# A change to a kernel

A Trainium2 kernel in raw Bass for eight cores. Each change is traced through the code before it is run; then its result is given, and at the end why.

## The inputs

The reference program's inputs, by name, type and shape, before any split over the cores:

~~~text
dense_ctx: float32 [1024, 16]
ids: int32 [1024, 32]
tbl_0: float32 [125000, 64]
tbl_1: float32 [1000, 64]
tbl_2: float32 [125000, 64]
tbl_3: float32 [12500, 64]
tbl_4: float32 [125000, 64]
tbl_5: float32 [12500, 64]
tbl_6: float32 [1250, 64]
tbl_7: float32 [1000, 64]
tbl_8: float32 [12500, 64]
tbl_9: float32 [1000, 64]
tbl_10: float32 [12500, 64]
tbl_11: float32 [1000, 64]
tbl_12: float32 [12500, 64]
tbl_13: float32 [1250, 64]
tbl_14: float32 [1250, 64]
tbl_15: float32 [12500, 64]
tbl_16: float32 [12500, 64]
tbl_17: float32 [1000, 64]
tbl_18: float32 [12500, 64]
tbl_19: float32 [1250, 64]
tbl_20: float32 [1250, 64]
tbl_21: float32 [1000, 64]
tbl_22: float32 [1250, 64]
tbl_23: float32 [1250, 64]
tbl_24: float32 [1250, 64]
tbl_25: float32 [1250, 64]
tbl_26: float32 [1000, 64]
tbl_27: float32 [1000, 64]
tbl_28: float32 [1000, 64]
tbl_29: float32 [1000, 64]
tbl_30: float32 [1000, 64]
tbl_31: float32 [1000, 64]
W_top1: float32 [512, 512]
b_top1: float32 [512]
W_top2: float32 [512, 256]
b_top2: float32 [256]
W_top3: float32 [256, 1]
L0_rec_W: float32 [496, 64, 64]
~~~

## The kernel

This version passes the check below.

~~~python
from contextlib import ExitStack
import concourse.bass as bass
from concourse import mybir
FP32 = mybir.dt.float32
INT32 = mybir.dt.int32
ALU = mybir.AluOpType
ACT = mybir.ActivationFunctionType
AXIS = mybir.AxisListType
CORES = 8
BATCH, FIELDS, DIM, DENSE = 1024, 32, 64, 16
HID1, HID2 = 512, 256
PART = 128
ROWS = BATCH // CORES
PAIRS = FIELDS * (FIELDS - 1) // 2
FEATURES = PAIRS + DENSE
KT = FEATURES // PART
O1 = HID1 // PART
BANK = 512
BANK_PAIRS = BANK // DIM
STEP_PAIRS = 2 * BANK_PAIRS
assert ROWS == PART and FEATURES == KT * PART
RING = 3
PROD_RING = 6
ACT_SHARE = 5
ACT_SHARE_ALONE = 7
W_CHUNK = 8
FOLD_FROM = 22
WARM_UP = 20
SUM_LAG = 2
W_AHEAD = 2
TURN_BANKS = 2
GATHER_BOUND = 6
TURN_AHEAD = 2
Z_LAG = 6
def pair_row(i, j):
    return i * (2 * FIELDS - i - 1) // 2 + j - i - 1
def plan():
    halves, steps = ([], []), []
    for i in reversed(range(FIELDS - 1)):
        ends = list(range(i + 1, FIELDS, STEP_PAIRS)) + [FIELDS]
        if i == 0:
            ends.insert(-1, ends[-2] + BANK_PAIRS)
        for j, end in zip(ends, ends[1:]):
            chunks = []
            for c in range(j, end, BANK_PAIRS):
                half = 1 if i == 0 and j == ends[-3] else i % 2
                count = min(BANK_PAIRS, end - c)
                chunks.append((half, len(halves[half]), count))
                halves[half].extend(pair_row(i, c + k) for k in range(count))
            steps.append((i, j, end - j, chunks))
    assert len(halves[0]) == len(halves[1]) == PAIRS // 2
    return halves, steps
HALVES, STEPS = plan()
HALF_PAIRS = PAIRS // 2
NSTEPS = len(STEPS)
def first_step(i):
    return next(s for s, step in enumerate(STEPS) if step[0] == i)
def last_step_of_tile(k):
    return max(s for s, (i, j, n, _) in enumerate(STEPS)
               if pair_row(i, j) < PART * (k + 1) and pair_row(i, j) + n > PART * k)
def act_pairs(s):
    return STEPS[s][2] * (ACT_SHARE if folds(s) else ACT_SHARE_ALONE) // STEP_PAIRS
def folds(s):
    return FOLD_FROM <= s < NSTEPS - 2
def w_loads():
    loads = []
    for at in range(0, HALF_PAIRS, W_CHUNK):
        end = min(at + W_CHUNK, HALF_PAIRS)
        need = min(s for s, step in enumerate(STEPS) for _, first, count in step[3]
                   if first < end and first + count > at)
        loads.append((need, "w", at, end))
    return sorted(loads) + [(NSTEPS, "w1", k, k + 1) for k in reversed(range(KT))]
W_LOADS = w_loads()
def load_of(what, place):
    return next(n for n, (_, kind, first, end) in enumerate(W_LOADS) if kind == what and first <= place < end)
def transposes():
    uses = []
    for m in reversed(range(FIELDS // 2)):
        if m == FIELDS // 2 - 1:
            at = 0
        elif m >= FIELDS // 2 - GATHER_BOUND:
            at = first_step(2 * m + 1)
        else:
            at = first_step(2 * m + 1) - TURN_AHEAD
        uses.append((at, "x", m))
    uses += [(last_step_of_tile(k) + Z_LAG, "z", k) for k in range(1, KT)]
    uses.append((NSTEPS, "z", 0))
    return sorted(uses, key=lambda u: u[0])
TRANSPOSES = transposes()
FIELD_USE = {m: u for u, (_, what, m) in enumerate(TRANSPOSES) if what == "x"}
TILE_USE = {k: u for u, (_, what, k) in enumerate(TRANSPOSES) if what == "z"}
def build(nc, ids, dense, tables, W, W_top1, b_top1, W_top2, b_top2, W_top3, y):
    with ExitStack() as ctx:
        def sb(name, shape, dt=FP32):
            return ctx.enter_context(nc.sbuf_tensor(name, shape, dt))
        def ps(name, shape):
            return ctx.enter_context(nc.psum_tensor(name, shape, FP32))
        def sem(name):
            return ctx.enter_context(nc.semaphore(name))
        ids_sb = sb("ids_sb", [PART, FIELDS], INT32)
        rows = sb("rows", [PART, FIELDS, DIM])
        x_stat = sb("x_stat", [PART, FIELDS + 1, ROWS])
        w = sb("w", [PART, HALF_PAIRS * DIM])
        prod = sb("prod", [PART, PROD_RING, STEP_PAIRS, DIM])
        z = sb("z", [PART, FEATURES])
        zT = sb("zT", [PART, KT, ROWS])
        h1T = sb("h1T", [PART, O1, ROWS])
        w1 = sb("w1", [PART, KT, HID1])
        w2 = sb("w2", [PART, O1, HID2])
        w3_all = sb("w3_all", [PART, HID2])
        b1 = sb("b1", [PART, O1])
        b2_row = sb("b2_row", [1, HID2])
        ones = sb("ones", [1, ROWS])
        ident = sb("ident", [PART, PART])
        y_terms = sb("y_terms", [PART, HID2])
        y_sb = sb("y_sb", [PART, 1])
        left = ps("left", [PART, RING, STEP_PAIRS, DIM])
        turned = ps("turned", [PART, TURN_BANKS, BANK // ROWS, ROWS])
        h1_slot, h2_slot = NSTEPS % RING, (NSTEPS + 1) % RING
        h1_acc = left[:, h1_slot, :, :].rearrange("p (h n) e -> p h (n e)", h=2)
        h2_acc = left[:, h2_slot, 0:HID2 // DIM, :].rearrange("p n e -> p (n e)")
        ids_in = sem("ids_in")
        fields_in = [sem(f"fields_in{m}") for m in range(FIELDS // 2)]
        loads_in = [sem(f"loads_in{n}") for n in range(len(W_LOADS))]
        dense_in, b1_in, b2_in, w3_in = sem("dense_in"), sem("b1_in"), sem("b2_in"), sem("w3_in")
        w2_in, folded = sem("w2_in"), sem("folded")
        ident_zeroed, ident_made = sem("ident_zeroed"), sem("ident_made")
        x_zeroed, ones_made = sem("x_zeroed"), sem("ones_made")
        turned_ready, turned_copied = sem("turned_ready"), sem("turned_copied")
        left_ready, prod_ready = sem("left_ready"), sem("prod_ready")
        act_summed, dve_summed = sem("act_summed"), sem("dve_summed")
        h1_ready, h1_relu, h2_ready = sem("h1_ready"), sem("h1_relu"), sem("h2_ready")
        y_ready, y_out = sem("y_ready"), sem("y_out")
        ACT_STEPS = [s for s in range(NSTEPS) if act_pairs(s)]
        def act_sums(s):
            return sum(t <= s for t in ACT_STEPS)
        block = ctx.enter_context(nc.Block())
        @block.sync
        def _(sp):
            sp.dma_start(ids_sb[:, :], ids).then_inc(ids_in, 16)
            for n, (_, what, first, end) in enumerate(W_LOADS):
                if n >= W_AHEAD:
                    sp.wait_ge(loads_in[n - W_AHEAD], 16)
                if what == "w":
                    cols = slice(DIM * first, DIM * end)
                    sp.dma_start(w[:, cols], W[:, cols]).then_inc(loads_in[n], 16)
                else:
                    sp.dma_start(w1[:, first, :], W_top1[PART * first:PART * end, :]).then_inc(loads_in[n], 16)
            sp.dma_start(w2[:, :, :], W_top2.rearrange("(k p) n -> p k n", p=PART)).then_inc(w2_in, 16)
            sp.wait_ge(y_ready, 1)
            sp.dma_start(y, y_sb[:, :]).then_inc(y_out, 16)
            sp.wait_ge(y_out, 16)
        @block.gpsimd
        def _(pool):
            nc.gpsimd.memset(ident[:, :], 0.0).then_inc(ident_zeroed, 1)
            pool.wait_ge(ident_zeroed, 1)
            nc.gpsimd.affine_select(out=ident[:, :], in_=ident[:, :], compare_op=ALU.not_equal, fill=1.0,
                                    base=0, pattern=[[-1, PART]], channel_multiplier=1).then_inc(ident_made, 1)
            pool.wait_ge(ids_in, 16)
            for f in reversed(range(FIELDS)):
                nc.gpsimd.indirect_dma_start(
                    rows[:, f, :], None, tables[f][:, :],
                    bass.IndirectOffsetOnAxis(ap=ids_sb[:, f:f + 1], axis=0),
                ).then_inc(fields_in[f // 2], 16)
            for m in range(FIELDS // 2):
                pool.wait_ge(fields_in[m], 32)
            for s in range(NSTEPS):
                if folds(s):
                    pool.wait_ge(prod_ready, s + 1)
                    terms = prod[:, s % PROD_RING, act_pairs(s):STEPS[s][2], :]
                    nc.gpsimd.tensor_tensor(terms[:, :, 0:DIM // 2], terms[:, :, 0:DIM // 2],
                                            terms[:, :, DIM // 2:DIM], ALU.add).then_inc(folded, 1)
        @block.tensor
        def _(pe):
            def free_bank(u):
                if u >= TURN_BANKS:
                    pe.wait_ge(turned_copied, u - TURN_BANKS + 1)
            def turn_fields(m, u):
                pe.wait_ge(fields_in[m], 32)
                free_bank(u)
                nc.tensor.transpose(turned[:, u % TURN_BANKS, 0, :],
                                    rows[:, 2 * m:2 * m + 2, :].rearrange("p f d -> p (f d)"),
                                    ident[:, :]).then_inc(turned_ready, 1)
            def turn_tile(k, u):
                s = last_step_of_tile(k)
                pe.wait_ge(act_summed, act_sums(s))
                pe.wait_ge(dve_summed, s + 1)
                if k == KT - 1:
                    pe.wait_ge(dense_in, 16)
                free_bank(u)
                nc.tensor.transpose(turned[:, u % TURN_BANKS, 0, :], z[:, PART * k:PART * k + PART], ident[:, :]).then_inc(turned_ready, 1)
            def add_tile(k):
                pe.wait_ge(turned_copied, TILE_USE[k] + 1)
                pe.wait_ge(loads_in[load_of("w1", k)], 16)
                for o in range(O1):
                    at = ROWS * (o % 2)
                    last = nc.tensor.matmul(h1_acc[:, o // 2, at:at + ROWS], w1[:, k, PART * o:PART * o + PART],
                                            zT[:, k, :], start=(k == KT - 1 and o % 2 == 0), stop=(k == 0), skip_group_check=True)
                    if k == 0 and o % 2:
                        last.then_inc(h1_ready, 1)
            pe.wait_ge(ident_made, 1)
            loads_seen = set()
            for _ in range(WARM_UP):
                nc.tensor.matmul(left[:, 0, 0:2, :].rearrange("p n e -> p (n e)"), ident[:, :], ident[:, :],
                                 start=True, stop=True)
            pe.wait_ge(x_zeroed, 1)
            for s, (i, j, pairs, chunks) in enumerate(STEPS):
                if s >= RING:
                    pe.wait_ge(prod_ready, s - RING + 1)
                for u, (at, what, which) in enumerate(TRANSPOSES):
                    if at == s:
                        (turn_fields if what == "x" else turn_tile)(which, u)
                if s == first_step(i):
                    pe.wait_ge(turned_copied, FIELD_USE[i // 2] + 1)
                for c, (half, first, count) in enumerate(chunks):
                    for n in sorted({load_of("w", first), load_of("w", first + count - 1)} - loads_seen):
                        pe.wait_ge(loads_in[n], 16)
                        loads_seen.add(n)
                    last = nc.tensor.matmul(
                        left[:, s % RING, BANK_PAIRS * c:BANK_PAIRS * c + count, :].rearrange("p n e -> p (n e)"),
                        x_stat[:, i if half == i % 2 else FIELDS, :], w[:, DIM * first:DIM * (first + count)],
                        start=True, stop=True)
                last.then_inc(left_ready, 1)
            pe.wait_ge(prod_ready, NSTEPS - RING + 1)
            for k in reversed(range(1, KT)):
                add_tile(k)
            turn_tile(0, TILE_USE[0])
            pe.wait_ge(ones_made, 1)
            pe.wait_ge(b2_in, 16)
            pe.wait_ge(prod_ready, NSTEPS - RING + 2)
            nc.tensor.matmul(h2_acc, ones[:, :], b2_row[:, :], start=True, stop=False)
            add_tile(0)
            pe.wait_ge(w2_in, 16)
            for k in range(O1):
                pe.wait_ge(h1_relu, k + 1)
                last = nc.tensor.matmul(h2_acc, h1T[:, k, :], w2[:, k, :], start=False, stop=(k == O1 - 1))
            last.then_inc(h2_ready, 1)
        @block.vector
        def _(dve):
            nc.vector.memset(ones[:, :], 1.0).then_inc(ones_made, 1)
            nc.vector.memset(x_stat[:, :, :], 0.0).then_inc(x_zeroed, 1)
            def sum_rest(s):
                i, j, pairs, _ = STEPS[s]
                a = act_pairs(s)
                dve.wait_ge(prod_ready, s + 1)
                col = pair_row(i, j)
                if folds(s):
                    dve.wait_ge(folded, s - FOLD_FROM + 1)
                nc.vector.tensor_reduce(z[:, col + a:col + pairs],
                                        prod[:, s % PROD_RING, a:pairs, 0:DIM // 2 if folds(s) else DIM],
                                        AXIS.X, ALU.add).then_inc(dve_summed, 1)
            for s, (i, j, pairs, chunks) in enumerate(STEPS):
                dve.wait_ge(left_ready, s + 1)
                if s >= PROD_RING:
                    dve.wait_ge(dve_summed, s - PROD_RING + 1)
                    if act_sums(s - PROD_RING):
                        dve.wait_ge(act_summed, act_sums(s - PROD_RING))
                nc.vector.tensor_tensor(prod[:, s % PROD_RING, 0:pairs, :], left[:, s % RING, 0:pairs, :],
                                        rows[:, j:j + pairs, :], ALU.mult).then_inc(prod_ready, 1)
                if s >= SUM_LAG:
                    sum_rest(s - SUM_LAG)
            for s in range(NSTEPS - SUM_LAG, NSTEPS):
                sum_rest(s)
            dve.wait_ge(w3_in, 16)
            dve.wait_ge(h2_ready, 1)
            nc.vector.scalar_tensor_tensor(y_terms[:, :], h2_acc, 0.0, w3_all[:, :], ALU.max, ALU.mult,
                                           accum_out=y_sb[:, :]).then_inc(y_ready, 1)
        @block.scalar
        def _(act):
            act.dma_start(b1[:, :], b_top1).then_inc(b1_in, 16)
            act.dma_start(z[:, PAIRS:FEATURES], dense).then_inc(dense_in, 16)
            act.dma_start(b2_row[:, :], b_top2.rearrange("(a n) -> a n", a=1)).then_inc(b2_in, 16)
            act.dma_start(w3_all[:, :], W_top3.rearrange("n a -> a n").broadcast_to([PART, HID2])).then_inc(w3_in, 16)
            def copy_turned(u):
                at, what, which = TRANSPOSES[u]
                act.wait_ge(turned_ready, u + 1)
                if what == "z":
                    nc.scalar.copy(zT[:, which, :], turned[:, u % TURN_BANKS, 0, :]).then_inc(turned_copied, 1)
                    return
                even, odd = slice(0, DIM), slice(DIM, PART)
                copies = [(even, 2 * which, even)]
                if which < FIELDS // 2 - 1:
                    copies.append((odd, 2 * which + 1, odd))
                if which == 0:
                    copies.append((odd, FIELDS, even))
                for to, place, source in copies:
                    last = nc.scalar.copy(x_stat[to, place, :], turned[source, u % TURN_BANKS, 0, :])
                last.then_inc(turned_copied, 1)
            def sum_first(s):
                i, j, pairs, _ = STEPS[s]
                act.wait_ge(prod_ready, s + 1)
                col = pair_row(i, j)
                for k in range(act_pairs(s)):
                    terms = prod[:, s % PROD_RING, k, :]
                    last = nc.scalar.activation(terms, terms, ACT.Copy, accum_out=z[:, col + k:col + k + 1])
                last.then_inc(act_summed, 1)
            done = 0
            for s in range(NSTEPS):
                while done < len(TRANSPOSES) and TRANSPOSES[done][0] <= s + 2 and TRANSPOSES[done][0] < NSTEPS:
                    copy_turned(done)
                    done += 1
                if act_pairs(s):
                    sum_first(s)
            copy_turned(TILE_USE[0])
            act.wait_ge(b1_in, 16)
            for o in range(O1):
                if o % 2 == 0:
                    act.wait_ge(h1_ready, o // 2 + 1)
                at = ROWS * (o % 2)
                nc.scalar.activation(h1T[:, o, :], h1_acc[:, o // 2, at:at + ROWS], ACT.Relu,
                                     bias=b1[:, o:o + 1]).then_inc(h1_relu, 1)
def kernel(**inputs):
    import numpy as np
    import concourse.bacc as bacc
    from concourse.bass_utils import run_bass_kernel_spmd
    nc = bacc.Bacc("TRN2", target_bir_lowering=False, num_devices=CORES)
    W = np.asarray(inputs["L0_rec_W"])
    weights = {"W": np.ascontiguousarray(np.concatenate(
        [W[half].transpose(1, 0, 2).reshape(DIM, HALF_PAIRS * DIM) for half in HALVES]))}
    weights["b_top1"] = np.ascontiguousarray(np.asarray(inputs["b_top1"]).reshape(O1, PART).T)
    for name in [f"tbl_{f}" for f in range(FIELDS)] + ["W_top1", "W_top2", "b_top2", "W_top3"]:
        weights[name] = np.ascontiguousarray(inputs[name])
    batch = {name: np.asarray(inputs[name]) for name in ("ids", "dense_ctx")}
    in_maps = [{**{f"in_{n}": a for n, a in weights.items()},
                **{f"in_{n}": np.ascontiguousarray(a[ROWS * c:ROWS * (c + 1)]) for n, a in batch.items()}}
               for c in range(CORES)]
    ap = {name: nc.dram_tensor(name, a.shape, mybir.dt.from_np(a.dtype), kind="ExternalInput").ap()
          for name, a in in_maps[0].items()}
    y = nc.dram_tensor("out_y", (ROWS, 1), FP32, kind="ExternalOutput").ap()
    build(nc, ap["in_ids"], ap["in_dense_ctx"], [ap[f"in_tbl_{f}"] for f in range(FIELDS)], ap["in_W"],
          ap["in_W_top1"], ap["in_b_top1"], ap["in_W_top2"], ap["in_b_top2"], ap["in_W_top3"], y)
    r = run_bass_kernel_spmd(nc, in_maps, core_ids=list(range(CORES)))
    return np.concatenate([r.results[c]["out_y"] for c in range(CORES)])
~~~

## The check

Each version is built for the chip and then run in the instruction-level simulator with its race detector on. The run must end, and the outputs must be finite and agree with the reference within bounds. A version can fail by a data race, a semaphore race, a deadlock, NaN or inf, wrong values, a read of memory that it has not written, or a refusal by the build. The simulator fills memory that was never written with NaN and refuses most reads of bytes that still belong to an earlier tile.

## Change 1, to the kernel above

~~~diff
--- before.py
+++ after.py
@@ -15,75 +15,90 @@
 FEATURES = PAIRS + DENSE
 KT = FEATURES // PART
 O1 = HID1 // PART
+O2 = HID2 // PART
 BANK = 512
 BANK_PAIRS = BANK // DIM
-STEP_PAIRS = 2 * BANK_PAIRS
+BLOCKS = FIELDS // 2
 assert ROWS == PART and FEATURES == KT * PART
 RING = 3
-PROD_RING = 6
-ACT_SHARE = 5
-ACT_SHARE_ALONE = 7
-W_CHUNK = 8
-FOLD_FROM = 22
+PROD_RING = 8
 WARM_UP = 20
-SUM_LAG = 2
-W_AHEAD = 2
+MOVED_BLOCK = 8
+FOLD_BLOCK = 4
+ACT_SHARE = {False: 3, True: 3}
+SUM_LAG = {False: 1, True: 3}
+W_FIRST, W_CHUNK = (6, 14, 22, 22), 23
 TURN_BANKS = 2
 GATHER_BOUND = 6
 TURN_AHEAD = 2
 Z_LAG = 6
 def pair_row(i, j):
     return i * (2 * FIELDS - i - 1) // 2 + j - i - 1
+class Step:
+    def __init__(self, block, j, count, pieces, banks, fields):
+        self.block, self.j, self.count, self.pieces, self.banks, self.fields = block, j, count, pieces, banks, fields
+        self.near = fields is not None
+        self.fold = not self.near and block <= FOLD_BLOCK and not (block == 0 and j + 2 * BANK_PAIRS > FIELDS)
+        self.act = count if self.near else min(count, ACT_SHARE[self.fold] if count > 2 else count // 2)
+        self.places = []
+    def column(self, bank, k):
+        if self.near:
+            i = self.fields[k] - 1
+            return pair_row(i, i + 1)
+        return pair_row(2 * self.block + bank, self.j) + k
+    def columns(self):
+        return [self.column(b, k) for b in range(self.banks) for k in range(self.count)]
+def near_step(block, blocks):
+    fields = [2 * m + 1 for m in sorted(blocks)]
+    return Step(block, None, len(fields), [(0, 0, f - 1, f, 1) for f in fields], 1, fields)
 def plan():
-    halves, steps = ([], []), []
-    for i in reversed(range(FIELDS - 1)):
-        ends = list(range(i + 1, FIELDS, STEP_PAIRS)) + [FIELDS]
-        if i == 0:
-            ends.insert(-1, ends[-2] + BANK_PAIRS)
-        for j, end in zip(ends, ends[1:]):
-            chunks = []
-            for c in range(j, end, BANK_PAIRS):
-                half = 1 if i == 0 and j == ends[-3] else i % 2
-                count = min(BANK_PAIRS, end - c)
-                chunks.append((half, len(halves[half]), count))
-                halves[half].extend(pair_row(i, c + k) for k in range(count))
-            steps.append((i, j, end - j, chunks))
+    steps = []
+    for m in reversed(range(BLOCKS)):
+        if m == 0:
+            steps.append(near_step(0, (0, 1)))
+        for n, j in enumerate(range(2 * m + 2, FIELDS, BANK_PAIRS)):
+            count = min(BANK_PAIRS, FIELDS - j)
+            half = 1 if m == MOVED_BLOCK and n == 0 else 0
+            steps.append(Step(m, j, count, [(0, half, 2 * m, j, count), (1, 1, 2 * m + 1, j, count)], 2, None))
+        if m == MOVED_BLOCK:
+            steps.append(near_step(m, range(MOVED_BLOCK, BLOCKS)))
+        if m == 2:
+            steps.append(near_step(m, range(2, MOVED_BLOCK)))
+    halves = ([], [])
+    for step in steps:
+        for bank, half, i, j, count in step.pieces:
+            step.places.append(len(halves[half]))
+            halves[half].extend(pair_row(i, j + k) for k in range(count))
     assert len(halves[0]) == len(halves[1]) == PAIRS // 2
+    assert sorted(halves[0] + halves[1]) == list(range(PAIRS))
     return halves, steps
 HALVES, STEPS = plan()
 HALF_PAIRS = PAIRS // 2
 NSTEPS = len(STEPS)
-def first_step(i):
-    return next(s for s, step in enumerate(STEPS) if step[0] == i)
+FOLDS = [s for s, step in enumerate(STEPS) if step.fold]
+DVE_SUMS = [s for s, step in enumerate(STEPS) if step.act < step.count]
+def first_step(m):
+    return next(s for s, step in enumerate(STEPS) if step.block == m)
 def last_step_of_tile(k):
-    return max(s for s, (i, j, n, _) in enumerate(STEPS)
-               if pair_row(i, j) < PART * (k + 1) and pair_row(i, j) + n > PART * k)
-def act_pairs(s):
-    return STEPS[s][2] * (ACT_SHARE if folds(s) else ACT_SHARE_ALONE) // STEP_PAIRS
-def folds(s):
-    return FOLD_FROM <= s < NSTEPS - 2
+    return max(s for s, step in enumerate(STEPS) if any(PART * k <= c < PART * (k + 1) for c in step.columns()))
 def w_loads():
-    loads = []
-    for at in range(0, HALF_PAIRS, W_CHUNK):
-        end = min(at + W_CHUNK, HALF_PAIRS)
-        need = min(s for s, step in enumerate(STEPS) for _, first, count in step[3]
-                   if first < end and first + count > at)
-        loads.append((need, "w", at, end))
-    return sorted(loads) + [(NSTEPS, "w1", k, k + 1) for k in reversed(range(KT))]
+    ends, at = [], 0
+    for n in W_FIRST:
+        at += n
+        ends.append(at)
+    while at < HALF_PAIRS:
+        at = min(at + W_CHUNK, HALF_PAIRS)
+        ends.append(at)
+    return list(zip([0] + ends, ends))
 W_LOADS = w_loads()
-def load_of(what, place):
-    return next(n for n, (_, kind, first, end) in enumerate(W_LOADS) if kind == what and first <= place < end)
+def load_of(place):
+    return next(n for n, (first, end) in enumerate(W_LOADS) if first <= place < end)
 def transposes():
-    uses = []
-    for m in reversed(range(FIELDS // 2)):
-        if m == FIELDS // 2 - 1:
-            at = 0
-        elif m >= FIELDS // 2 - GATHER_BOUND:
-            at = first_step(2 * m + 1)
-        else:
-            at = first_step(2 * m + 1) - TURN_AHEAD
-        uses.append((at, "x", m))
-    uses += [(last_step_of_tile(k) + Z_LAG, "z", k) for k in range(1, KT)]
+    uses = [(0, "x", BLOCKS - 1)]
+    for m in reversed(range(BLOCKS - 1)):
+        at = first_step(m)
+        uses.append((at if m >= BLOCKS - GATHER_BOUND else at - TURN_AHEAD, "x", m))
+    uses += [(min(last_step_of_tile(k) + Z_LAG, NSTEPS), "z", k) for k in range(1, KT)]
     uses.append((NSTEPS, "z", 0))
     return sorted(uses, key=lambda u: u[0])
 TRANSPOSES = transposes()
@@ -99,56 +114,52 @@
             return ctx.enter_context(nc.semaphore(name))
         ids_sb = sb("ids_sb", [PART, FIELDS], INT32)
         rows = sb("rows", [PART, FIELDS, DIM])
-        x_stat = sb("x_stat", [PART, FIELDS + 1, ROWS])
+        x_stat = sb("x_stat", [PART, BLOCKS, ROWS])
+        x_moved = sb("x_moved", [PART, ROWS])
         w = sb("w", [PART, HALF_PAIRS * DIM])
-        prod = sb("prod", [PART, PROD_RING, STEP_PAIRS, DIM])
+        prod = sb("prod", [PART, PROD_RING, 2, BANK_PAIRS, DIM])
         z = sb("z", [PART, FEATURES])
         zT = sb("zT", [PART, KT, ROWS])
         h1T = sb("h1T", [PART, O1, ROWS])
+        h2T = sb("h2T", [PART, O2, ROWS])
         w1 = sb("w1", [PART, KT, HID1])
         w2 = sb("w2", [PART, O1, HID2])
-        w3_all = sb("w3_all", [PART, HID2])
+        w3 = sb("w3", [PART, O2])
         b1 = sb("b1", [PART, O1])
-        b2_row = sb("b2_row", [1, HID2])
-        ones = sb("ones", [1, ROWS])
+        b2 = sb("b2", [PART, O2])
         ident = sb("ident", [PART, PART])
-        y_terms = sb("y_terms", [PART, HID2])
-        y_sb = sb("y_sb", [PART, 1])
-        left = ps("left", [PART, RING, STEP_PAIRS, DIM])
+        y_sb = sb("y_sb", [1, ROWS])
+        left = ps("left", [PART, RING, 2, BANK_PAIRS, DIM])
         turned = ps("turned", [PART, TURN_BANKS, BANK // ROWS, ROWS])
         h1_slot, h2_slot = NSTEPS % RING, (NSTEPS + 1) % RING
-        h1_acc = left[:, h1_slot, :, :].rearrange("p (h n) e -> p h (n e)", h=2)
-        h2_acc = left[:, h2_slot, 0:HID2 // DIM, :].rearrange("p n e -> p (n e)")
+        h1_acc = left[:, h1_slot, :, :, :].rearrange("p h n e -> p h (n e)")
+        h2_acc = left[:, h2_slot, :, :, :].rearrange("p h n e -> p h (n e)")
+        y_bank = TILE_USE[0] % TURN_BANKS
+        y_acc = turned[0:1, 1 - y_bank, 0, :]
         ids_in = sem("ids_in")
-        fields_in = [sem(f"fields_in{m}") for m in range(FIELDS // 2)]
-        loads_in = [sem(f"loads_in{n}") for n in range(len(W_LOADS))]
-        dense_in, b1_in, b2_in, w3_in = sem("dense_in"), sem("b1_in"), sem("b2_in"), sem("w3_in")
-        w2_in, folded = sem("w2_in"), sem("folded")
+        fields_in = [sem(f"fields_in{m}") for m in range(BLOCKS)]
+        w_in = [sem(f"w_in{n}") for n in range(len(W_LOADS))]
+        w1_in, w2_in, w3_in = sem("w1_in"), sem("w2_in"), sem("w3_in")
+        dense_in, b1_in, b2_in = sem("dense_in"), sem("b1_in"), sem("b2_in")
         ident_zeroed, ident_made = sem("ident_zeroed"), sem("ident_made")
-        x_zeroed, ones_made = sem("x_zeroed"), sem("ones_made")
         turned_ready, turned_copied = sem("turned_ready"), sem("turned_copied")
-        left_ready, prod_ready = sem("left_ready"), sem("prod_ready")
+        left_ready, prod_ready, folded = sem("left_ready"), sem("prod_ready"), sem("folded")
         act_summed, dve_summed = sem("act_summed"), sem("dve_summed")
-        h1_ready, h1_relu, h2_ready = sem("h1_ready"), sem("h1_relu"), sem("h2_ready")
-        y_ready, y_out = sem("y_ready"), sem("y_out")
-        ACT_STEPS = [s for s in range(NSTEPS) if act_pairs(s)]
-        def act_sums(s):
-            return sum(t <= s for t in ACT_STEPS)
+        h1_ready, h1_relu, h2_ready, h2_relu = sem("h1_ready"), sem("h1_relu"), sem("h2_ready"), sem("h2_relu")
+        y_added, y_ready, y_out = sem("y_added"), sem("y_ready"), sem("y_out")
+        def dve_sums(s):
+            return sum(t <= s for t in DVE_SUMS)
         block = ctx.enter_context(nc.Block())
         @block.sync
         def _(sp):
             sp.dma_start(ids_sb[:, :], ids).then_inc(ids_in, 16)
-            for n, (_, what, first, end) in enumerate(W_LOADS):
-                if n >= W_AHEAD:
-                    sp.wait_ge(loads_in[n - W_AHEAD], 16)
-                if what == "w":
-                    cols = slice(DIM * first, DIM * end)
-                    sp.dma_start(w[:, cols], W[:, cols]).then_inc(loads_in[n], 16)
-                else:
-                    sp.dma_start(w1[:, first, :], W_top1[PART * first:PART * end, :]).then_inc(loads_in[n], 16)
+            for n, (first, end) in enumerate(W_LOADS):
+                cols = slice(DIM * first, DIM * end)
+                sp.dma_start(w[:, cols], W[:, cols]).then_inc(w_in[n], 16)
+            sp.dma_start(w1[:, :, :], W_top1.rearrange("(k p) n -> p k n", p=PART)).then_inc(w1_in, 16)
             sp.dma_start(w2[:, :, :], W_top2.rearrange("(k p) n -> p k n", p=PART)).then_inc(w2_in, 16)
             sp.wait_ge(y_ready, 1)
-            sp.dma_start(y, y_sb[:, :]).then_inc(y_out, 16)
+            sp.dma_start(y.rearrange("b a -> a b"), y_sb[:, :]).then_inc(y_out, 16)
             sp.wait_ge(y_out, 16)
         @block.gpsimd
         def _(pool):
@@ -162,14 +173,13 @@
                     rows[:, f, :], None, tables[f][:, :],
                     bass.IndirectOffsetOnAxis(ap=ids_sb[:, f:f + 1], axis=0),
                 ).then_inc(fields_in[f // 2], 16)
-            for m in range(FIELDS // 2):
+            for m in range(BLOCKS):
                 pool.wait_ge(fields_in[m], 32)
-            for s in range(NSTEPS):
-                if folds(s):
-                    pool.wait_ge(prod_ready, s + 1)
-                    terms = prod[:, s % PROD_RING, act_pairs(s):STEPS[s][2], :]
-                    nc.gpsimd.tensor_tensor(terms[:, :, 0:DIM // 2], terms[:, :, 0:DIM // 2],
-                                            terms[:, :, DIM // 2:DIM], ALU.add).then_inc(folded, 1)
+            for s in FOLDS:
+                pool.wait_ge(prod_ready, s + 1)
+                terms = prod[:, s % PROD_RING, :, STEPS[s].act:STEPS[s].count, :]
+                nc.gpsimd.tensor_tensor(terms[:, :, :, 0:DIM // 2], terms[:, :, :, 0:DIM // 2],
+                                        terms[:, :, :, DIM // 2:DIM], ALU.add).then_inc(folded, 1)
         @block.tensor
         def _(pe):
             def free_bank(u):
@@ -183,15 +193,15 @@
                                     ident[:, :]).then_inc(turned_ready, 1)
             def turn_tile(k, u):
                 s = last_step_of_tile(k)
-                pe.wait_ge(act_summed, act_sums(s))
-                pe.wait_ge(dve_summed, s + 1)
+                pe.wait_ge(act_summed, s + 1)
+                pe.wait_ge(dve_summed, dve_sums(s))
                 if k == KT - 1:
                     pe.wait_ge(dense_in, 16)
                 free_bank(u)
-                nc.tensor.transpose(turned[:, u % TURN_BANKS, 0, :], z[:, PART * k:PART * k + PART], ident[:, :]).then_inc(turned_ready, 1)
+                nc.tensor.transpose(turned[:, u % TURN_BANKS, 0, :], z[:, PART * k:PART * k + PART],
+                                    ident[:, :]).then_inc(turned_ready, 1)
             def add_tile(k):
                 pe.wait_ge(turned_copied, TILE_USE[k] + 1)
-                pe.wait_ge(loads_in[load_of("w1", k)], 16)
                 for o in range(O1):
                     at = ROWS * (o % 2)
                     last = nc.tensor.matmul(h1_acc[:, o // 2, at:at + ROWS], w1[:, k, PART * o:PART * o + PART],
@@ -199,109 +209,128 @@
                     if k == 0 and o % 2:
                         last.then_inc(h1_ready, 1)
             pe.wait_ge(ident_made, 1)
+            for _ in range(WARM_UP):
+                nc.tensor.matmul(left[:, 0, 0, 0:2, :].rearrange("p n e -> p (n e)"), ident[:, :], ident[:, :],
+                                 start=True, stop=True)
             loads_seen = set()
-            for _ in range(WARM_UP):
-                nc.tensor.matmul(left[:, 0, 0:2, :].rearrange("p n e -> p (n e)"), ident[:, :], ident[:, :],
-                                 start=True, stop=True)
-            pe.wait_ge(x_zeroed, 1)
-            for s, (i, j, pairs, chunks) in enumerate(STEPS):
+            for s, step in enumerate(STEPS):
                 if s >= RING:
                     pe.wait_ge(prod_ready, s - RING + 1)
                 for u, (at, what, which) in enumerate(TRANSPOSES):
                     if at == s:
                         (turn_fields if what == "x" else turn_tile)(which, u)
-                if s == first_step(i):
-                    pe.wait_ge(turned_copied, FIELD_USE[i // 2] + 1)
-                for c, (half, first, count) in enumerate(chunks):
-                    for n in sorted({load_of("w", first), load_of("w", first + count - 1)} - loads_seen):
-                        pe.wait_ge(loads_in[n], 16)
-                        loads_seen.add(n)
-                    last = nc.tensor.matmul(
-                        left[:, s % RING, BANK_PAIRS * c:BANK_PAIRS * c + count, :].rearrange("p n e -> p (n e)"),
-                        x_stat[:, i if half == i % 2 else FIELDS, :], w[:, DIM * first:DIM * (first + count)],
-                        start=True, stop=True)
+                if s == first_step(step.block):
+                    pe.wait_ge(turned_copied, FIELD_USE[step.block] + 1)
+                for n, ((bank, half, i, j, count), place) in enumerate(zip(step.pieces, step.places)):
+                    for load in sorted({load_of(place), load_of(place + count - 1)} - loads_seen):
+                        pe.wait_ge(w_in[load], 16)
+                        loads_seen.add(load)
+                    at = slice(DIM * half, DIM * half + DIM)
+                    k = n if step.near else 0
+                    x = x_stat[at, i // 2, :] if half == i % 2 else x_moved[at, :]
+                    last = nc.tensor.matmul(left[:, s % RING, bank, k:k + count, :].rearrange("p n e -> p (n e)"),
+                                            x, w[at, DIM * place:DIM * (place + count)], start=True, stop=True)
                 last.then_inc(left_ready, 1)
             pe.wait_ge(prod_ready, NSTEPS - RING + 1)
+            pe.wait_ge(w1_in, 16)
+            for u, (at, what, which) in enumerate(TRANSPOSES):
+                if at == NSTEPS and which:
+                    turn_tile(which, u)
             for k in reversed(range(1, KT)):
                 add_tile(k)
             turn_tile(0, TILE_USE[0])
-            pe.wait_ge(ones_made, 1)
-            pe.wait_ge(b2_in, 16)
+            add_tile(0)
             pe.wait_ge(prod_ready, NSTEPS - RING + 2)
-            nc.tensor.matmul(h2_acc, ones[:, :], b2_row[:, :], start=True, stop=False)
-            add_tile(0)
             pe.wait_ge(w2_in, 16)
             for k in range(O1):
                 pe.wait_ge(h1_relu, k + 1)
-                last = nc.tensor.matmul(h2_acc, h1T[:, k, :], w2[:, k, :], start=False, stop=(k == O1 - 1))
-            last.then_inc(h2_ready, 1)
+                for t in range(O2):
+                    last = nc.tensor.matmul(h2_acc[:, t, 0:ROWS], w2[:, k, PART * t:PART * t + PART], h1T[:, k, :],
+                                            start=(k == 0), stop=(k == O1 - 1))
+                    if k == O1 - 1:
+                        last.then_inc(h2_ready, 1)
+            pe.wait_ge(w3_in, 16)
+            pe.wait_ge(turned_copied, TILE_USE[0])
+            for t in range(O2):
+                pe.wait_ge(h2_relu, t + 1)
+                last = nc.tensor.matmul(y_acc, w3[:, t:t + 1], h2T[:, t, :], start=(t == 0), stop=(t == O2 - 1))
+            last.then_inc(y_added, 1)
         @block.vector
         def _(dve):
-            nc.vector.memset(ones[:, :], 1.0).then_inc(ones_made, 1)
-            nc.vector.memset(x_stat[:, :, :], 0.0).then_inc(x_zeroed, 1)
-            def sum_rest(s):
-                i, j, pairs, _ = STEPS[s]
-                a = act_pairs(s)
-                dve.wait_ge(prod_ready, s + 1)
-                col = pair_row(i, j)
-                if folds(s):
-                    dve.wait_ge(folded, s - FOLD_FROM + 1)
-                nc.vector.tensor_reduce(z[:, col + a:col + pairs],
-                                        prod[:, s % PROD_RING, a:pairs, 0:DIM // 2 if folds(s) else DIM],
-                                        AXIS.X, ALU.add).then_inc(dve_summed, 1)
-            for s, (i, j, pairs, chunks) in enumerate(STEPS):
+            def multiply(s):
+                step = STEPS[s]
                 dve.wait_ge(left_ready, s + 1)
                 if s >= PROD_RING:
-                    dve.wait_ge(dve_summed, s - PROD_RING + 1)
-                    if act_sums(s - PROD_RING):
-                        dve.wait_ge(act_summed, act_sums(s - PROD_RING))
-                nc.vector.tensor_tensor(prod[:, s % PROD_RING, 0:pairs, :], left[:, s % RING, 0:pairs, :],
-                                        rows[:, j:j + pairs, :], ALU.mult).then_inc(prod_ready, 1)
-                if s >= SUM_LAG:
-                    sum_rest(s - SUM_LAG)
-            for s in range(NSTEPS - SUM_LAG, NSTEPS):
+                    dve.wait_ge(act_summed, s - PROD_RING + 1)
+                    if dve_sums(s - PROD_RING):
+                        dve.wait_ge(dve_summed, dve_sums(s - PROD_RING))
+                out = prod[:, s % PROD_RING, 0:step.banks, 0:step.count, :]
+                factor = left[:, s % RING, 0:step.banks, 0:step.count, :]
+                if step.near:
+                    fields = rows[:, step.fields[0]:step.fields[-1] + 1:2, :]
+                    nc.vector.tensor_tensor(out[:, 0, :, :], factor[:, 0, :, :], fields, ALU.mult).then_inc(prod_ready, 1)
+                    return
+                fields = rows[:, step.j:step.j + step.count, :].rearrange("p n e -> p (n e)")
+                nc.vector.tensor_tensor(out.rearrange("p h n e -> p h (n e)"), factor.rearrange("p h n e -> p h (n e)"),
+                                        fields.unsqueeze(1).broadcast_to([PART, 2, step.count * DIM]),
+                                        ALU.mult).then_inc(prod_ready, 1)
+            def sum_rest(s):
+                step = STEPS[s]
+                dve.wait_ge(prod_ready, s + 1)
+                if step.fold:
+                    dve.wait_ge(folded, FOLDS.index(s) + 1)
+                n = step.count - step.act
+                first, second = step.column(0, step.act), step.column(1, step.act)
+                out = z[:, first:first + 2 * (second - first)].rearrange("p (h n) -> p h n", h=2)[:, :, 0:n]
+                terms = prod[:, s % PROD_RING, :, step.act:step.count, 0:DIM // 2 if step.fold else DIM]
+                nc.vector.tensor_reduce(out, terms, AXIS.X, ALU.add).then_inc(dve_summed, 1)
+            summed = 0
+            for s in range(NSTEPS):
+                multiply(s)
+                while summed < len(DVE_SUMS) and DVE_SUMS[summed] <= s - SUM_LAG[STEPS[DVE_SUMS[summed]].fold]:
+                    sum_rest(DVE_SUMS[summed])
+                    summed += 1
+            for s in DVE_SUMS[summed:]:
                 sum_rest(s)
-            dve.wait_ge(w3_in, 16)
-            dve.wait_ge(h2_ready, 1)
-            nc.vector.scalar_tensor_tensor(y_terms[:, :], h2_acc, 0.0, w3_all[:, :], ALU.max, ALU.mult,
-                                           accum_out=y_sb[:, :]).then_inc(y_ready, 1)
+            dve.wait_ge(h2_ready, 2)
+            dve.wait_ge(b2_in, 16)
+            nc.vector.tensor_scalar(h2T[:, 1, :], h2_acc[:, 1, 0:ROWS], b2[:, 1:2], 0.0, ALU.add, ALU.max).then_inc(h2_relu, 1)
+            dve.wait_ge(y_added, 1)
+            nc.vector.tensor_copy(y_sb[:, :], y_acc).then_inc(y_ready, 1)
         @block.scalar
         def _(act):
             act.dma_start(b1[:, :], b_top1).then_inc(b1_in, 16)
             act.dma_start(z[:, PAIRS:FEATURES], dense).then_inc(dense_in, 16)
-            act.dma_start(b2_row[:, :], b_top2.rearrange("(a n) -> a n", a=1)).then_inc(b2_in, 16)
-            act.dma_start(w3_all[:, :], W_top3.rearrange("n a -> a n").broadcast_to([PART, HID2])).then_inc(w3_in, 16)
+            with nc.allow_non_contiguous_dma(reason="a bias and a column, 1 KB each"):
+                act.dma_start(b2[:, :], b_top2.rearrange("(t p) -> p t", p=PART)).then_inc(b2_in, 16)
+                act.dma_start(w3[:, :], W_top3.rearrange("(t p) a -> p (t a)", p=PART)).then_inc(w3_in, 16)
             def copy_turned(u):
                 at, what, which = TRANSPOSES[u]
                 act.wait_ge(turned_ready, u + 1)
+                source = turned[:, u % TURN_BANKS, 0, :]
                 if what == "z":
-                    nc.scalar.copy(zT[:, which, :], turned[:, u % TURN_BANKS, 0, :]).then_inc(turned_copied, 1)
+                    nc.scalar.copy(zT[:, which, :], source).then_inc(turned_copied, 1)
                     return
-                even, odd = slice(0, DIM), slice(DIM, PART)
-                copies = [(even, 2 * which, even)]
-                if which < FIELDS // 2 - 1:
-                    copies.append((odd, 2 * which + 1, odd))
-                if which == 0:
-                    copies.append((odd, FIELDS, even))
-                for to, place, source in copies:
-                    last = nc.scalar.copy(x_stat[to, place, :], turned[source, u % TURN_BANKS, 0, :])
-                last.then_inc(turned_copied, 1)
+                if which == MOVED_BLOCK:
+                    nc.scalar.copy(x_moved[DIM:PART, :], source[0:DIM, :])
+                nc.scalar.copy(x_stat[:, which, :], source).then_inc(turned_copied, 1)
             def sum_first(s):
-                i, j, pairs, _ = STEPS[s]
+                step = STEPS[s]
                 act.wait_ge(prod_ready, s + 1)
-                col = pair_row(i, j)
-                for k in range(act_pairs(s)):
-                    terms = prod[:, s % PROD_RING, k, :]
-                    last = nc.scalar.activation(terms, terms, ACT.Copy, accum_out=z[:, col + k:col + k + 1])
+                for bank in range(step.banks):
+                    for k in range(step.act):
+                        terms = prod[:, s % PROD_RING, bank, k, :]
+                        col = step.column(bank, k)
+                        last = nc.scalar.activation(terms, terms, ACT.Copy, accum_out=z[:, col:col + 1])
                 last.then_inc(act_summed, 1)
             done = 0
             for s in range(NSTEPS):
                 while done < len(TRANSPOSES) and TRANSPOSES[done][0] <= s + 2 and TRANSPOSES[done][0] < NSTEPS:
                     copy_turned(done)
                     done += 1
-                if act_pairs(s):
-                    sum_first(s)
-            copy_turned(TILE_USE[0])
+                sum_first(s)
+            for u in range(done, len(TRANSPOSES)):
+                copy_turned(u)
             act.wait_ge(b1_in, 16)
             for o in range(O1):
                 if o % 2 == 0:
@@ -309,6 +338,9 @@
                 at = ROWS * (o % 2)
                 nc.scalar.activation(h1T[:, o, :], h1_acc[:, o // 2, at:at + ROWS], ACT.Relu,
                                      bias=b1[:, o:o + 1]).then_inc(h1_relu, 1)
+            act.wait_ge(b2_in, 16)
+            act.wait_ge(h2_ready, 1)
+            nc.scalar.activation(h2T[:, 0, :], h2_acc[:, 0, 0:ROWS], ACT.Relu, bias=b2[:, 0:1]).then_inc(h2_relu, 1)
 def kernel(**inputs):
     import numpy as np
     import concourse.bacc as bacc
~~~

### Trace

1. The diff, in order.
- Constants: `PROD_RING` 6 to 8, per-kind `ACT_SHARE` and `SUM_LAG`, new `W_FIRST`/`W_CHUNK`.
- `Step`/`plan()`: steps now cover a block of two fields, one field per bank, plus "near" steps for pairs (2m, 2m+1).
- `w_loads`, `transposes`: chunk ends and use order.
- Buffers: `x_stat` holds 16 blocks; `x_moved`, `h2T`, `w3`, `b2` are new; `prod` and `left` are split by bank; `y_acc` lies in `turned`.
- Semaphores: `w_in`, `w1_in`, `h2_relu`, `y_added` are new; `ones_made` and `x_zeroed` go.
- SP: unthrottled W loads, one w1 load, a transposed y store.
- Pool: folds over two banks.
- PE: 64-row matmuls, transposed layer 2, a matmul for y.
- DVE: broadcast multiply, strided sums, one layer-2 relu.
- Act: whole-block copies, sums of every step, the other layer-2 relu.

2. Plan. Block m gives 30-2m pairs per field, 240 in total over the blocks. Half 1 has 240 plus 8 moved (block 8, j=18, count 8), which is 248. Half 0 has 240-8+16 near, also 248. Both asserts hold.
Steps: s0..s3 are blocks 14..11; s4-5 block 10; s6-7 block 9; s8-9 block 8; s10 near; s11-12 block 7; s13-15, s16-18, s19-21 and s22-24 are blocks 6, 5, 4, 3; s25-28 block 2; s29 near; s30-33 block 1; s34 near; s35-38 block 0. NSTEPS is 39, `h1_slot` 0, `h2_slot` 1.

3. W places. Chunk ends are 6, 20, 42, 64, 87, ..., 248, twelve loads. A piece of at most 8 places touches at most two loads, and both ends are waited for. `places` follows the order of `halves`, from which the host packs W. The values match.

4. Transposes. Last steps of tiles 3, 2, 1, 0 are 10, 29, 29, 38, so the z uses fall at 16, 35, 35, 39. In order: x15..x5 are u0..u10, z3 is u11, x4..x0 are u12..u16, z1 u17, z2 u18, z0 u19. Thus `y_bank` is 1 and `y_acc` is bank 0. Its last transpose is u18, and `pe.wait_ge(turned_copied, TILE_USE[0])` waits for 19, which covers u18's copy.

5. Can PE, Act and DVE lock? At s=33 Act copies u17 and u18 (at 35 <= 35). PE reaches step 35 after `prod_ready` 33 and needs `act_summed` 30; Act has already posted 33. It needs `dve_sums(29)` = 28, the last being s28, a fold with lag 3, issued after multiply(31). Multiply(32) needs only `act_summed` 25. At s=14 Act copies z3: PE needs 11 act sums, and 14 exist. In general Act at s needs PE at s+2, hence multiply(s-1), hence act sum s-9. No cycle appears.

6. Matmul operands. Half 0 reads partitions 0-63 and half 1 reads 64-127, in both `x_stat` and `w`. Do different row tiles meet in one bank? An ordinary step puts half 0 in bank 0 and half 1 in bank 1; s8 puts half 1 in both; near steps use half 0 in bank 0 only. A slot is rewritten only after `prod_ready`, so an older row tile there has finished. The warm-up in slot 0 precedes transposes whose copies PE waits for before s0. The Trainium skill's tensor engine page says matmuls complete in program order. Closed.

7. First writers. `nc.scalar.copy(x_stat[:, which, :], source)` fills both halves of every block, so the removed memset is not needed. `x_moved[DIM:PART, :]` is written by the copy before it, at block 8 (u7), and s8 waits for `turned_copied` 8. ScalarE is a strict FIFO, and only rows 64-127 are read.

8. Multiply and sums. Near s10 reads `rows[:, 17:32:2]`, eight fields, and near s34 reads fields 1 and 3; all were waited for by their transposes, which precede `left_ready`. The sum's output stride is pair_row(2m+1,j)-pair_row(2m,j) = 30-2m; for s0 the slice is 492..495, split 2 by 2, and n=1. It stays clear of dense at 496. Fold, Act and DVE parts of a `prod` slot are disjoint or ordered by `folded`. Slot reuse waits for `act_summed` s-7 and the matching `dve_summed`; the fold precedes its DVE sum. Near steps have act equal to count, so nothing is left for DVE.

9. Layer 1 and layer 2. `h1_acc` in slot 0 waits for `prod_ready` 37 (s36); `h2_acc` in slot 1 waits for 38 (s37). For k=3 PE increments `h2_ready` at t=0 and t=1. The two halves are in separate banks, so Act may read t=0 while PE writes t=1. The products have the orientation w2ᵀ h1ᵀ, with `b2[p, t]` as the per-partition bias; the algebra is right.

10. Who increments `h2_relu`? Act: `nc.scalar.activation(h2T[:, 0, :], ...).then_inc(h2_relu, 1)` after `h2_ready` 1. DVE: `nc.vector.tensor_scalar(h2T[:, 1, :], ...).then_inc(h2_relu, 1)` after `h2_ready` 2. PE: `pe.wait_ge(h2_relu, t + 1)` at t=0 waits for 1, then reads `h2T[:, 0, :]`.
Does anything make Act's increment the first? Act starts one matmul earlier at best, but no wait of DVE depends on Act's layer-2 relu: DVE waits only for `h2_ready` 2 and `b2_in`. The architecture page of the Trainium skill says engines run in parallel and synchronize only through semaphores. If DVE finishes first, the value is 1 and PE reads `h2T[:, 0, :]` while Act may still be writing it. The wait for 1 can be met by either engine's increment. At t=1 the wait for 2 is sound, but that comes after the t=0 read. The suspicion stands.

11. Remaining places. `y_added` is incremented once and waited for by DVE; `y_ready` then gates the store from `y_sb`. `fields_in` takes two increments of 16 from gathers and is waited for at 32, the full count. `turned_copied` has only Act as incrementer, `dve_summed` only DVE, `folded` only Pool. `W_top3.rearrange("(t p) a -> p (t a)")` merges a size-1 axis; whether the builder accepts that is not visible. PSUM use is 6+2 banks, as before.

12. Weighing. Plan, slots, ring waits and banks close. The certain fault is the shared `h2_relu`: two unordered engines count into it, and the t=0 wait accepts either. The numbers may well come out right in a timed run, since Act tends to start first, but a race detector should report the wait itself. The possible data race on `h2T[:, 0, :]` follows from the same wait and ranks second. The forecast is a semaphore race.

Verdict before the run: it fails with a semaphore race (chance of passing: 6 in 100).

### Result

The version failed with a semaphore race.

~~~text
SemaphoreRace: DVE (I-733) increments semaphore 147:h2_relu from 1 to 2 and is not ordered after PE (I-498)'s wait for it >= 1, which can be met by Activation (I-1047) (incremented it to 1) and also by this update: on hardware the wait may pass after either.
~~~

## Trying a fix

Step 10 found it: PE (I-498) waits for `h2_relu` >= 1 at t=0, Activation (I-1047) raised 147:h2_relu to 1, and DVE (I-733), here second, could be first. On this shared semaphore, with the two engines unordered, only the full count `O2` identifies both writers, so the patched wait asks for it.

~~~diff
--- before.py
+++ after.py
@@ -253,5 +253,5 @@
             pe.wait_ge(turned_copied, TILE_USE[0])
             for t in range(O2):
-                pe.wait_ge(h2_relu, t + 1)
+                pe.wait_ge(h2_relu, O2)
                 last = nc.tensor.matmul(y_acc, w3[:, t:t + 1], h2T[:, t, :], start=(t == 0), stop=(t == O2 - 1))
             last.then_inc(y_added, 1)
~~~

`h2_relu` gets exactly two increments, one from Activation and one from DVE, so a wait for 2 is met only after both halves of `h2T` are written, in either order. Neither increment depends on PE's y matmuls, so no cycle arises; both need only `h2_ready`, `b2_in` and earlier work. No semaphore or buffer is added. The remaining risk is a fault that the early stop hid in the y matmuls, the copy from `y_acc` or the transposed store; the trace found none. Chance of passing: 90 in 100.

The patched version passed the check.

The pass confirms that a wait for the full count removes the race, and that the transposed tail builds and gives right values; it was not run on a chip. The patch cures the fault with more order than needed: the `t=0` matmul reads only `h2T[:, 0, :]` but now waits for DVE's half too, giving up that overlap. A semaphore per half, waited for at 1, would keep it.

## Why change 1 failed

The deciding rule is settled from the tools' source: where every increment of the semaphore is 1, as here, an increment that a wait for at least a count did not count is safe only if it is ordered after the wait or after the increments that the wait counted. DVE's was ordered after neither.

Before the change one DVE instruction, `nc.vector.scalar_tensor_tensor`, did the layer-2 relu, so no second engine signalled.

A chip could be harmed: if DVE finished first, the matmul could read `h2T[:, 0, :]` before Act had written it (not run).

The trace in hindsight. The forecast was right. Step 10 decided it, and its sentence "The wait for 1 can be met by either engine's increment" is what the message says. Step 5 holds on a recount, with its 11 and 14 act sums and "multiply(s-1), hence act sum s-9" (`PROD_RING` is 8). The patched version's pass settles the deadlock question of step 5, in the simulator, and the rearranged `W_top3` of step 11, which the builder accepted. Step 6 rests on the code and the skill page, since nothing shown says that the check looks for row tiles meeting in a bank.

To carry over. When two engines signal the same semaphore, check whether a wait for a partial count can be met by the engine that did not write the operand read next. Such a wait is sound if the other engine's increment is ordered after the wait or after the increment that it is meant to count; otherwise it needs the full count, or a semaphore for each engine if the overlap is to stay.
